# A change to a kernel

A Trainium2 kernel in raw Bass. Each change is traced through the code before it is run; then its result is given, and at the end why.

## The inputs

The reference program's inputs, by name, type and shape:

~~~text
x: float32 [625, 512]
src: int32 [20000]
dst: int32 [20000]
edge_type_3: int32 [20000]
node_type_3: int32 [625]
L0_gnn_W_rel: float32 [3, 512, 512]
L0_gnn_b_rel: float32 [3, 512]
L0_gnn_W_self: float32 [3, 512, 512]
L0_gnn_b_self: float32 [3, 512]
L0_ffn_ln_g: float32 [512]
L0_ffn_ln_b: float32 [512]
L0_ffn_wg_group: float32 [512, 4]
L0_ffn_wg_inner: float32 [4, 512, 8]
L0_ffn_W1: float32 [4, 8, 512, 64]
L0_ffn_b1: float32 [4, 8, 64]
L0_ffn_W2: float32 [4, 8, 64, 512]
L0_ffn_b2: float32 [4, 8, 512]
L0_ffn_gln_g: float32 [4, 512]
L0_ffn_gln_b: float32 [4, 512]
L1_gnn_W1l: float32 [512, 512]
L1_gnn_b1l: float32 [512]
L1_gnn_W1r: float32 [512, 512]
L1_gnn_W2l: float32 [512, 512]
L1_gnn_b2l: float32 [512]
L1_gnn_W2r: float32 [512, 512]
L1_gnn_ln1_w: float32 [512]
L1_gnn_ln1_b: float32 [512]
L1_gnn_ln2_w: float32 [512]
L1_gnn_ln2_b: float32 [512]
L1_ffn_ln_g: float32 [512]
L1_ffn_ln_b: float32 [512]
L1_ffn_w_r: float32 [8, 512]
L1_ffn_b_r: float32 [8]
L1_ffn_W1: float32 [8, 512, 2048]
L1_ffn_b1: float32 [8, 2048]
L1_ffn_W2: float32 [8, 2048, 512]
L1_ffn_b2: float32 [8, 512]
~~~

## The kernel

This version passes the check below. Parts that the changes do not touch are left out, as marked.

~~~python
from contextlib import ExitStack
import numpy as np
import concourse.bass as bass
from concourse import mybir
F32 = mybir.dt.float32
F32R = mybir.dt.float32r
F16 = mybir.dt.float16
I32 = mybir.dt.int32
U32 = mybir.dt.uint32
U16 = mybir.dt.uint16
ALU = mybir.AluOpType
ACT = mybir.ActivationFunctionType
AX = mybir.AxisListType
N = 625
D = 512
NT, TP = 5, 125
NP2 = N + 1
HALF = [(0, 314), (314, 312)]
KD = D // 128
E = 20000
ET = E // TP
UNR = 4
EG = ET // UNR
NR = 3
CW = NR * TP
SUB = [(0, 63), (63, 62)]
NS = NT * len(SUB)
FLAGS = [(0, 3), (3, 6), (6, 9), (9, 10)]
G0, E0 = 4, 8
NX = 8
DH = 2048
SLOTS = 256
NI = 12
# ... lines 34 to 36 left out
HU = 1024
STATIC = 36
# ... lines 39 to 58 stand in the diff
    if k < 6:
        return "work", WORK["SELF"] + 5 * (k - 2)
# ... lines 61 to 65 left out
def gnn_moe(nc, x_in, ids_in, ntype_in, rows_in, wstat, wmoe, gate_in, b1_0, b2_0, glnb_in,
            rb_in, b1_1, b2_1, out):
    with ExitStack() as ctx:
# ... lines 69 to 71 left out
        def sem(name):
            if name not in sems:
                sems[name] = ctx.enter_context(nc.semaphore(name))
            return sems[name]
        X = sb("X", [TP, NT, D])
        U = sb("U", [128, NT, D])
        Z = sb("Z", [128, NT, D])
        HB = sb("HB", [128, NT, D])
        rows = sb("rows", [TP, 6, D])
        raw = sb("raw", [128, RING, HU])
        wsp = sb("wsp", [128, RING, 2, HU], F32R)
        XT = sb("XT", [128, 2, KD, NP2], F32R)
# ... lines 84 to 89 left out
        ident = sb("ident", [128, 128])
        tri = sb("tri", [TP, TP], F16)
        ones = sb("ones", [128, 128], F32R)
# ... lines 93 to 98 left out
        mv = sb("mv", [TP, NT, 2])
        std = sb("std", [TP, NT])
        rs = sb("rs", [TP, NT])
# ... lines 102 to 106 left out
        p12 = sb("p12", [TP, NT, 5, 2])
# ... lines 108 to 120 left out
        gsl = sb("gsl", [TP, NT, 4])
        gcur = sb("gcur", [TP, NT, 2])
# ... lines 123 to 132 left out
        Y = big(TP, 0, 2, NR * NT, D)
# ... lines 134 to 144 left out
        XS = big(TP, 0, 2, NT, D)
        AT = big(TP, 2 * NT * D, 2, NT, NP2)
# ... lines 147 to 150 left out
        S = big(TP, o, NT, SLOTS)
# ... lines 152 to 154 left out
        ST = big(128, o, 2, N)
        o += 2 * N
        YS = big(128, o, 2, 2, D)
        assert o + 4 * D <= BIGW
        zf, uf, hf = flat(Z), flat(U), flat(HB)
# ... lines 160 to 171 left out
        gT = uf[0:8, 1256:1256 + NP2]
        bT = uf[0:8, 1882:1882 + D]
        i8 = hf[0:TP, 2000:2200].bitcast(U32).rearrange("p (a b n) -> p a b n", a=NT, b=5)
# ... lines 175 to 181 stand in the diff
        marked = uf[0:1, 0:800].rearrange("p (a c n) -> p a c n", a=2, c=NS)
        present = uf[0:1, 1024:1424].rearrange("p (c n) -> p c n", c=NS)
# ... lines 184 to 187 left out
        gsv = hf[0:TP, 1130:1170].rearrange("p (a n) -> p a n", a=NT)
        gw_raw = hf[:, 600:776].rearrange("p (a n) -> p a n", a=KD)
        mk = hf[:, 800:928]
# ... lines 191 to 195 left out
        s1 = hf[0:TP, 1250:1250 + NT * SLOTS].rearrange("p (a n) -> p a n", a=NT)
        hid = zf[:, 0:1024].rearrange("p (b c s) -> p b c s", b=2, c=2)
# ... lines 198 to 209 stand in the diff
        ln_std, ln_mom, ln_out = sem("ln_std"), sem("ln_moments"), sem("ln_out")
        xt_hi, y_hi, y_lo = sem("xt_hi"), sem("y_hi"), sem("y_lo")
        oh_ready, oh_used = sem("onehot_ready"), sem("onehot_used")
        ac_hi, ag_hi, ag_lo = sem("ac_hi"), sem("ag_hi"), sem("ag_lo")
        ex_in, ex_out = sem("exp_in"), sem("exp_out")
        gates_ready, gt_hi = sem("gates_ready"), sem("gates_t_hi")
        relu_done, f2_done, ht_hi, ht_lo = sem("relu_done"), sem("gated"), sem("ht_hi"), sem("ht_lo")
        xs_src, xs_hi, xs_lo = sem("xs_source"), sem("xs_hi"), sem("xs_lo")
# ... lines 218 to 227 stand in the diff
                                                  sem("ys_hi"), sem("ys_lo"))
        sc_full, sc_added = sem("scattered"), sem("scatter_added")
        out_done = sem("out_landed")
# ... lines 231 to 255 stand in the diff
            sp.wait_ge(out_done, 16)
        @block.gpsimd
        def _(pool):
            def io(o_, pattern, mul):
                pool.iota(o_, pattern, base=0, channel_multiplier=mul,
                          allow_small_or_imprecise_dtypes=True).then_inc(iotas, 1)
# ... lines 262 to 270 left out
            def lo(slot):
                pool.tensor_tensor(wsp[:, slot, 1, :], raw[:, slot, :],
                                   wsp[:, slot, 0, :].bitcast(F32), ALU.subtract).then_inc(weight_lo, 1)
            for n in range(STATIC):
                pool.wait_ge(weight_hi, n + 1)
                lo(n % RING)
            pool.wait_ge(rows_free, 4)
            io(siota, [[1, SLOTS]], 0)
            pool.wait_ge(items_ready, 1)
# ... lines 280 to 287 stand in the diff
                for r in range(n):
                    act.dma_start(rows[:, dst0 + r, :],
                                  rows_in[src0 + r:src0 + r + 1, :].partition_broadcast(TP)
                                  .rearrange("p a n -> p (a n)")).then_inc(sem_, 16)
            act.dma_start(gw_raw, gate_in).then_inc(small_in, 16)
            act.dma_start(nti[:, :], ntype_in).then_inc(small_in, 16)
            act.dma_start(b1c[:, :], b1_0).then_inc(small_in, 16)
# ... lines 295 to 298 left out
            def copy(dst, src, sem_):
                act.activation(dst, src, ACT.Copy).then_inc(sem_, 1)
            def hi_unit(k):
                if k >= STATIC // 2:
                    return
                for n in (2 * k, 2 * k + 1):
                    act.wait_ge(raw_in[n % RING], 16 * (n // RING + 1))
                    if k >= 2:
                        kind, v = unit_end(k - 2)
                        act.wait_ge(work_full if kind == "work" else acc_full, v)
                    copy(wsp[:, n % RING, 0, :], raw[:, n % RING, :], weight_hi)
            def norm(name):
                act.wait_ge(ln_mom, LN[name] + 1)
# ... lines 312 to 322 stand in the diff
                    copy(XS[:, 0, j, :], (U, U, Z)[s][0:TP, j, :], xs_hi)
# ... lines 324 to 330 left out
            def gate_exp(s):
                act.wait_ge(ex_in, s + 1)
                act.activation(ex[:, :, :], ex[:, :, :], ACT.Exp).then_inc(ex_out, 1)
# ... lines 334 to 409 left out
            norm("c2")
            norm("x3")
# ... lines 412 to 420 stand in the diff
                act.wait_ge(raw_in[k % RING], i * (16 * PER_ITEM // RING)
                            + 16 * ((STATIC + k) // RING + 1))
# ... lines 423 to 464 left out
        def _(pe):
            w = [0]
            a = [0]
            def work():
                k = w[0]
                if k >= 3:
                    pe.wait_ge(work_drained, k - 2)
                w[0] += 1
                return bank_w(k)
            def acc(j):
                if a[0] >= NT:
                    pe.wait_ge(acc_drained, a[0] - NT + 1)
                a[0] += 1
                return ps[j]
            def three(o_, terms, start, stop):
                last = None
                for n, (lh, ll, rh, rl) in enumerate(terms):
                    for m, (l, r) in enumerate([(lh, rh), (lh, rl), (ll, rh)]):
                        last = pe.matmul(o_, l, r, start=start and n == 0 and m == 0,
                                         stop=stop and n == len(terms) - 1 and m == 2)
                return last
            def weights(k):
# ... lines 487 to 501 stand in the diff
            def logits(name, c0, n):
                assert w[0] == WORK[name]
                for t0, tw in HALF:
                    three(work()[0:n, 0:tw],
                          [(gw[:, 0, kc, c0:c0 + n], gw[:, 1, kc, c0:c0 + n],
                            XT[:, 0, kc, t0:t0 + tw], XT[:, 1, kc, t0:t0 + tw])
                           for kc in range(KD)], True, True).then_inc(work_full, 1)
            def logits_back(name, src, n):
                assert w[0] == WORK[name]
                b = work()
                for j in range(NT):
                    last = pe.transpose(b[0:TP, n * j:n * j + n], src[0:n, TP * j:TP * j + TP],
                                        ident[0:n, 0:n])
# ... lines 515 to 522 stand in the diff
                for j in range(NT):
                    rows_by(work()[0:TP, :], XT, j, r).then_inc(work_full, 1)
# ... lines 525 to 543 left out
            for c in range(NT):
# ... lines 545 to 547 left out
                for h, (d0, dw) in enumerate(SUB):
# ... lines 549 to 552 left out
                    with pe.Fori(first, end) as it:
                        for u in range(UNR):
                            pe.wait_ge(oh_ready, before + it * UNR + (u + 1))
                            for j in range(NT):
                                last = pe.matmul(
# ... lines 558 to 561 left out
                            last.then_inc(oh_used, 1)
                for j in range(NT):
                    pe.matmul(ps[j][0:TP, 0:CW], zero[:, 0:TP], zero[:, 0:CW],
                              start=False, stop=True).then_inc(acc_full, 1)
# ... lines 566 to 577 stand in the diff
            logits("LI", 4, 32)
            pe.wait_ge(work_drained, WORK["LIB"])
            logits_back("LIB", logT[0], 32)
            pe.wait_ge(gates_ready, 1)
            for width, sl in ((32, None), (G0, 4)):
                for t0, t1 in PARTS:
                    b = work()
                    for j in range(t0, t1):
                        src = (gat[:, j, 0:4, :].rearrange("p a b -> p (a b)") if sl is None
                               else gat[:, j, 4, 0:G0])
                        last = pe.transpose(b[0:width, TP * (j - t0):TP * (j - t0 + 1)], src,
# ... lines 589 to 604 left out
            def second(g, k):
                weights(k)
                pe.wait_ge(ht_lo, 8 * (g + 1))
                for j in range(NT):
                    sl = slice(TP * j, TP * j + TP)
                    b = acc(j)[0:TP, :]
                    three(b, [(HT[:, g % 2, 0, cc, sl], HT[:, g % 2, 1, cc, sl], wpart(k, cc, 0),
                               wpart(k, cc, 1)) for cc in range(KD)], True, False)
                    three(b, [(IW[:, 0, sl], IW[:, 1, sl], B2[:, 0, g, :], B2[:, 1, g, :])],
                          False, True).then_inc(acc_full, 1)
            hidden(0, 6)
            hidden(1, 7)
            second(0, 8)
# ... lines 618 to 631 stand in the diff
                banks = [acc(j)[0:TP, :] for j in range(NT)]
# ... lines 633 to 635 left out
                if s == 0:
                    pe.wait_ge(at_lo, NT)
                    for c0, cw in HALF:
                        b = work()
                        for part in range(2):
                            for j in range(NT):
                                last = pe.matmul(b[:, 0:cw], ones[0:TP, :], AT[:, part, j, c0:c0 + cw],
# ... lines 643 to 652 left out
                pe.wait_ge(ag_lo, 2 * KD * (s + 1))
                for j in range(NT):
                    three(banks[j], [(AG[:, 0, kc, TP * j:TP * j + TP], AG[:, 1, kc, TP * j:TP * j + TP],
# ... lines 656 to 666 stand in the diff
            logits_back("LRB", logT[0], NX)
            pe.wait_ge(sel_ready, 1)
# ... lines 669 to 673 left out
            for j in range(NT):
                last = pe.matmul(b[:, 64:72], ones_h[:, :], sel16[:, j, :], start=j == 0, stop=j == NT - 1)
            last.then_inc(work_full, 1)
            for t0, t1 in PARTS:
                b = work()
                for j in range(t0, t1):
                    last = pe.transpose(b[0:NX, TP * (j - t0):TP * (j - t0 + 1)], gat[:, j, 0, :],
# ... lines 681 to 697 stand in the diff
                for dk in range(KD):
                    if dk >= 2:
                        pe.wait_ge(xc_lo, i * KD + (KD + dk - 1))
                    elif not isinstance(i, int):
                        pe.wait_ge(sc_added, i * NT + NT)
                    for j in range(NT):
                        for part in range(2):
                            last = pe.matmul(ps[6 + dk % 2][:, 0:SLOTS],
# ... lines 706 to 708 left out
            def scatter(i):
                pe.wait_ge(st_ready, i + 1)
                pe.wait_ge(ys_lo, i * 2 + 2)
                for j in range(NT):
                    if j >= 2:
                        pe.wait_ge(sc_added, i * NT + (j - 1))
                    for h in range(2):
                        for part in range(2):
                            last = pe.matmul(ps[6 + j % 2][0:TP, :], ST[:, h, TP * j:TP * j + TP],
                                             YS[:, part, h, :], start=h == 0 and part == 0,
                                             stop=h == 1 and part == 1)
                    last.then_inc(sc_full, 1)
# ... lines 721 to 727 stand in the diff
                        for f in range(2):
# ... lines 729 to 739 left out
                    else:
                        pe.wait_ge(hd_lo, i * 16 + (2 * q + 2))
                        for h in range(tiles):
                            hs = slice(128 * h, 128 * h + 128)
                            last = three(ps[h][:, :],
                                         [(HD[:, q % 2, 0, f, hs], HD[:, q % 2, 1, f, hs],
                                           wh[:, f, :], wl[:, f, :]) for f in range(2)], q == 0, q == 7)
                            if q == 7:
                                last.then_inc(o_full, 2 // tiles)
# ... lines 749 to 754 stand in the diff
                    item(i, 2)
# ... lines 756 to 759 left out
        def _(dve):
            steps = [0]
            def did(ins):
                ins.then_inc(step, 1)
                steps[0] += 1
            def settle():
                dve.wait_ge(step, steps[0])
            def minus(dst, src, hi, sem_=None):
                ins = dve.tensor_tensor(dst, src, hi.bitcast(F32), ALU.subtract)
                if sem_ is None:
                    did(ins)
                else:
                    ins.then_inc(sem_, 1)
            def stat(j, src):
                did(dve.bn_stats(stats[:, j, :], src[0:TP, j, :]))
            def moments(name):
                settle()
                for j in range(NT):
                    ins = dve.bn_aggr(mv[:, j, :], stats[:, j, :])
                    if j < NT - 1:
                        did(ins)
                ins.then_inc(ln_mom, 1)
                dve.wait_ge(ln_std, LN[name] + 1)
                did(dve.reciprocal(rs[:, :], std[:, :]))
                settle()
            def norm(name, src, dst, ready=0):
                for j in range(ready, NT):
                    stat(j, src)
                moments(name)
                for j in range(NT):
# ... lines 790 to 796 stand in the diff
                for j in range(NT):
                    did(dve.scalar_tensor_tensor(dst[0:TP, j, :], src[0:TP, j, :], mv[:, j, 0:1],
# ... lines 799 to 806 stand in the diff
                    dve.wait_ge(work_full, WORK[name] + q + 1)
                    dve.tensor_copy(to[:, c0:c0 + cw], bank_w(WORK[name] + q)[0:n, 0:cw]
                                    ).then_inc(work_drained, 1)
# ... lines 810 to 824 stand in the diff
                    for p in range(n):
# ... lines 826 to 843 left out
                for c, (o_, last) in enumerate(((gat, False), (eqt, True))):
# ... lines 845 to 850 left out
                    did(dve.tensor_tensor(o_[:, :, 0:n, :], o_[:, :, 0:n, :],
                                          p12[:, :, 0:n, c:c + 1].to_broadcast(shape), ALU.mult))
                settle()
# ... lines 854 to 867 stand in the diff
            did(dve.tensor_copy(etype, ids[:, 2, :]))
            dve.wait_ge(small_in, 80)
# ... lines 870 to 872 left out
            minus(gw[:, 1, :, :], gw_raw, gw[:, 0, :, :])
# ... lines 874 to 882 stand in the diff
            for t in range(1, NR):
                settle()
# ... lines 885 to 891 stand in the diff
            for n in range(NR * NT):
                k = WORK["Y"] + n
# ... lines 894 to 997 left out
            dve.nop().then_inc(rows_free, 1)
# ... lines 999 to 1007 stand in the diff
            dve.wait_ge(work_full, k + 1)
# ... lines 1009 to 1096 left out
            hidden(2)
            settle()
# ... lines 1099 to 1104 stand in the diff
                    weigh(g, j)
                settle()
                for j in range(NT):
# ... lines 1108 to 1120 stand in the diff
            transposed("T3")
            for j in range(NT):
                dve.wait_ge(xs_hi, j + 1)
# ... lines 1124 to 1138 left out
            def conv(s):
# ... lines 1140 to 1152 left out
                for j in range(NT):
                    n = ACC[("C1", "C2")[s]] + j
                    dve.wait_ge(acc_full, n + 1)
                    dve.tensor_tensor(Z[0:TP, j, :], ps[j][0:TP, :], rows[:, 3 * s, :],
                                      ALU.add).then_inc(acc_drained, 1)
# ... lines 1158 to 1167 stand in the diff
            transposed("T4")
            for j in range(NT):
                dve.wait_ge(xs_hi, NT + j + 1)
# ... lines 1171 to 1182 left out
            for j in range(NT):
                did(dve.scalar_tensor_tensor(X[:, j, :], Z[0:TP, j, :], rs[:, j:j + 1],
                                             X[:, j, :], ALU.mult, ALU.add))
            settle()
# ... lines 1187 to 1208 stand in the diff
                              rbt[:, :].unsqueeze(1).to_broadcast([TP, NT, NX]), ALU.add
# ... lines 1210 to 1217 stand in the diff
            did(dve.tensor_tensor(gsb, it, idxf[:, :, 0, 1:2].to_broadcast(shape), ALU.is_equal))
# ... lines 1219 to 1226 stand in the diff
            did(dve.tensor_scalar(cum[:, 1, :], b[:, 64:72], 0.5, None, ALU.is_gt))
            for lim in (SLOTS + 0.5, 2 * SLOTS + 0.5):
# ... lines 1229 to 1260 left out
            dve.tensor_copy(items[:, 0:NI], itf[:, :]).then_inc(items_ready, 1)
            did(dve.tensor_scalar(cbase, cbase, float(SLOTS), None, ALU.mult))
            settle()
            dve.tensor_tensor(gsv, b[0:TP, 0:40].rearrange("p (a b) -> p a b", a=NT),
# ... lines 1265 to 1303 stand in the diff
            def s_second(j):
                return dve.scalar_tensor_tensor(S[:, j, :], siota, gcur[:, j, 1:2], s1[:, j, :],
                                                ALU.is_equal, ALU.add)
            dve.wait_ge(iotas, 9)
            for j in range(NT):
                did(s_first(j))
            settle()
# ... lines 1311 to 1321 stand in the diff
                    dve.wait_ge(xc_hi, done + (dk + 1))
                    minus(XC[:, 1, dk, :], ps[6 + dk % 2][:, 0:SLOTS], XC[:, 0, dk, :], xc_lo)
            def scattered(i):
                for j in range(NT):
                    dve.wait_ge(sc_full, i * NT + (j + 1))
# ... lines 1327 to 1332 stand in the diff
                    ins.then_inc(loop, 1)
                def hidden_low(q):
                    for f in range(2):
                        n = 2 * q + f
                        dve.wait_ge(hd_hi, i * 16 + (n + 1))
# ... lines 1338 to 1347 stand in the diff
                    n += 1
# ... lines 1349 to 1352 left out
                    for c in range(2):
                        loop_did(dve.scalar_tensor_tensor(junk, R4[:, c, :], sid[:, h:h + 1],
                                                          R4[:, 2 + c, :], ALU.is_equal, ALU.mult,
                                                          accum_out=gs[:, h, c:c + 1]))
# ... lines 1357 to 1362 stand in the diff
                loop_did(dve.tensor_scalar(gcur[:, :, :], gcur[:, :, :], -float(SLOTS), None, ALU.add))
# ... lines 1364 to 1370 left out
                for j in range(NT):
# ... lines 1372 to 1377 stand in the diff
                for h in range(2):
                    dve.wait_ge(o_full, i * 2 + (h + 1))
                    dve.tensor_scalar(ysf[:, h, :], ps[h][:, :], gsum[:, h:h + 1], None,
                                      ALU.mult).then_inc(ys_done, 1)
# ... lines 1382 to 1408 left out
    rows = [a["L0_gnn_b_rel"], a["L0_gnn_b_self"], a["L0_ffn_ln_g"][None], a["L0_ffn_ln_b"][None],
            a["L0_ffn_gln_g"]]
# ... lines 1411 to 1429 left out
~~~

## The check

Each version is built for the chip and then run in the instruction-level simulator with its race detector on. The run must end, and the outputs must be finite and agree with the reference within bounds. A version can fail by a data race, a semaphore race, a deadlock, NaN or inf, wrong values, a read of memory that it has not written, or a refusal by the build. The simulator fills memory that was never written with NaN and refuses most reads of bytes that still belong to an earlier tile.

## Change 1, to the kernel above

~~~diff
--- before.py
+++ after.py
@@ -39,20 +39,27 @@
 PER_ITEM = 16
 RING = 4
 PARTS = [(0, 3), (3, 5)]
+SPAN = [(0, 313), (313, 312)]
 WORK, ACC = {}, {}
 _n = 0
-for _name, _uses in [("T0", 8), ("Y", 15), ("FLAG", 4), ("SELF", 15), ("AGG", 5), ("T1", 8), ("LG", 2), ("T2", 8),
-                     ("LGB", 1), ("LI", 2), ("LIB", 1), ("GT", 4), ("FF", 64), ("GB", 5), ("T3", 8),
-                     ("DEG", 2), ("AG1", 8), ("T4", 8), ("AG2", 8), ("T5", 8), ("LR", 2), ("LRB", 1), ("POS", 1),
-                     ("GX", 2), ("FB", 5), ("DG", 5), ("END", 0)]:
+for _name, _uses in [("T0", 5), ("Y", 15), ("FLAG", 4), ("SELF", 15), ("AGG", 5), ("T1", 5), ("LG", 2), ("T2", 5),
+                     ("LGB", 1), ("LI", 2), ("LIB", 1), ("GT", 4), ("FF", 64), ("GB", 5), ("T3", 5),
+                     ("DEG", 2), ("AG1", 8), ("T4", 5), ("AG2", 8), ("T5", 5), ("LR", 2), ("LRB", 1),
+                     ("POS", 1), ("GX", 2), ("DGT", 2), ("END", 0)]:
     WORK[_name] = _n
     _n += _uses
 _n = 0
-for _name, _uses in [("CNT", 25), ("MOE", 20), ("C1", 5), ("C2", 5), ("END", 0)]:
+for _name, _uses in [("CNT", 25), ("MOE", 20), ("C1", 5), ("C2", 5), ("FB", 5), ("DG", 8), ("END", 0)]:
     ACC[_name] = _n
     _n += _uses
 LN = {n: i for i, n in enumerate(["x0", "x1", "z", "g0", "g1", "g2", "g3", "x2", "c1", "c2", "x3", "w0"])}
 LN_OUT = {n: i for i, n in enumerate(["x0", "x1", "x2", "x3"])}
+def on_vector(k):
+    return k % 4 == 3
+def pool_lows(k):
+    return k + 1 - (k + 1) // 4
+def vector_lows(k):
+    return (k + 1) // 4
 def unit_end(k):
     if k < 3:
         return "work", WORK["Y"] + 5 * (k + 1)
@@ -175,7 +182,8 @@
         b2f = hf[0:32, 0:D]
         b2m = hf[0:32, D:2 * D]
         R4 = uf[:, 0:4 * N].rearrange("p (a n) -> p a n", a=4)
-        dg = [hf[0:TP, 500 * i:500 * i + 500].rearrange("p (a n) -> p a n", a=4) for i in range(2)]
+        g4T = hf[0:4, 0:N]
+        pick = zf[0:4, 0:512].rearrange("p (v n) -> p v n", v=4)
         gsb = hf[0:TP, 1040:1080].rearrange("p (a n) -> p a n", a=NT)
         eq1 = hf[0:TP, 1080:1120].rearrange("p (a n) -> p a n", a=NT)
         cbase = hf[0:128, 1120:1128]
@@ -198,12 +206,12 @@
         ysf = zf[:, 1024:2048].rearrange("p (a n) -> p a n", a=2)
         siota = rows[:, 5, 0:SLOTS]
         ps = [ctx.enter_context(nc.psum_tensor(f"bank{i}", [128, 512], F32)) for i in range(8)]
-        x_in_s, ids_in_s, small_in = sem("x_landed"), sem("ids_landed"), sem("small_landed")
+        x_in_s, ids_in_s, small_in = [sem(f"x_landed{j}") for j in range(NT)], sem("ids_landed"), sem("small_landed")
         rows_in_s = [sem(f"rows_landed{i}") for i in range(4)]
         bt_in = [sem(f"bias_rows_landed{i}") for i in range(2)]
         b2_in = sem("b2_landed")
         raw_in = [sem(f"raw_landed{i}") for i in range(RING)]
-        weight_hi, weight_lo = sem("weight_hi"), sem("weight_lo")
+        weight_hi, weight_lo, weight_lo_v = sem("weight_hi"), sem("weight_lo"), sem("weight_lo_by_vector")
         work_full, work_drained = sem("work_full"), sem("work_drained")
         acc_full, acc_drained = sem("acc_full"), sem("acc_drained")
         iotas, step = sem("iotas_made"), sem("vector_step")
@@ -218,10 +226,11 @@
         at_hi, at_lo = sem("at_hi"), sem("at_lo")
         flags_ready, spans_ready = sem("chunk_flags_ready"), sem("spans_ready")
         zeros_ready = sem("zeros_ready")
-        consts_ready, u_free, z_done = sem("constants_ready"), sem("u_free"), sem("z_done")
+        consts_ready, u_free, z_done, c1_done = (sem("constants_ready"), sem("u_free"), sem("z_done"),
+                                                 sem("conv1_normed"))
         rows_free = sem("rows_free")
-        sel_ready, diag_ready, items_ready = sem("sel_ready"), sem("diag_ready"), sem("items_ready")
-        route_ready, s_ready, st_ready = sem("route_ready"), sem("s_ready"), sem("st_ready")
+        sel_ready, gsl_ready, items_ready = sem("sel_ready"), sem("slots_ready"), sem("items_ready")
+        s_ready, st_ready = sem("s_ready"), sem("st_ready")
         xc_full, xc_hi, xc_lo = sem("xc_full"), sem("xc_hi"), sem("xc_lo")
         h_full, hid_done, hd_hi, hd_lo = sem("h_full"), sem("hid_done"), sem("hd_hi"), sem("hd_lo")
         w2_used, o_full, ys_done, ys_hi, ys_lo = (sem("w2_used"), sem("o_full"), sem("ys_done"),
@@ -231,25 +240,33 @@
         block = ctx.enter_context(nc.Block())
         def bank_w(k):
             return ps[5 + k % 3]
+        def blocks(k):
+            return bank_w(k)[:, 0:KD * TP].rearrange("p (a n) -> p a n", a=KD)
         @block.sync
         def _(sp):
-            sp.dma_start(X[:, :, :], x_in).then_inc(x_in_s, 16)
+            for j in range(NT):
+                sp.dma_start(X[:, j, :], x_in[:, j, :]).then_inc(x_in_s[j], 16)
             sp.dma_start(ids, ids_in).then_inc(ids_in_s, 16)
             for n in range(STATIC):
                 if n >= RING:
                     sp.wait_ge(weight_lo, n - RING + 1)
                 sp.dma_start(raw[:, n % RING, :], wstat[n]).then_inc(raw_in[n % RING], 16)
+            def slot_free(i, k):
+                if on_vector(k):
+                    sp.wait_ge(weight_lo_v, i * 4 + (1 + vector_lows(k - RING)))
+                else:
+                    sp.wait_ge(weight_lo, i * 12 + (STATIC + pool_lows(k - RING)))
             sp.wait_ge(items_ready, 1)
             n_items = sp.value_load(items[0:1, NI:NI + 1], min_val=1, max_val=NI)
             with sp.Fori(0, n_items) as i:
                 e = sp.value_load(items[0:1, bass.ds(i, 1)], min_val=0, max_val=NX - 1)
                 for k in range(PER_ITEM):
-                    sp.wait_ge(weight_lo, i * PER_ITEM + (STATIC + k - RING + 1))
+                    slot_free(i, k)
                     sp.dma_start(raw[:, k % RING, :],
                                  wmoe[bass.ds(e, 1), k].rearrange("a p n -> (a p) n")
                                  ).then_inc(raw_in[k % RING], 16)
             for k in range(RING):
-                sp.wait_ge(weight_lo, n_items * PER_ITEM + (STATIC + k - RING + 1))
+                slot_free(n_items, k)
                 sp.dma_start(raw[:, k, :], wmoe[0, k]).then_inc(raw_in[k], 16)
             sp.wait_ge(sc_added, n_items * NT + NT)
             sp.dma_start(out, X[:, :, :]).then_inc(out_done, 16)
@@ -280,8 +297,9 @@
             n_items = pool.value_load(items[0:1, NI:NI + 1], min_val=1, max_val=NI)
             with pool.Fori(0, n_items) as i:
                 for k in range(PER_ITEM):
-                    pool.wait_ge(weight_hi, i * PER_ITEM + (STATIC + k + 1))
-                    lo(k % RING)
+                    if not on_vector(k):
+                        pool.wait_ge(weight_hi, i * PER_ITEM + (STATIC + k + 1))
+                        lo(k % RING)
         @block.scalar
         def _(act):
             def rows_load(dst0, src0, n, sem_):
@@ -312,11 +330,9 @@
                 act.activation(std[:, :], mv[:, :, 1], ACT.Sqrt, bias=epst[:, 0:1]).then_inc(ln_std, 1)
             def transposed(name):
                 k = WORK[name]
-                for dk in range(KD):
-                    for a, b in PARTS:
-                        act.wait_ge(work_full, k + 1)
-                        copy(XT[:, 0, dk, TP * a:TP * b], bank_w(k)[:, 0:TP * (b - a)], xt_hi)
-                        k += 1
+                for j in range(NT):
+                    act.wait_ge(work_full, k + j + 1)
+                    copy(XT[:, 0, :, TP * j:TP * j + TP], blocks(k + j), xt_hi)
             def split_rows(s):
                 for j in range(NT):
                     act.wait_ge(xs_src, NT * s + j + 1)
@@ -412,9 +428,9 @@
             norm("w0")
             transposed("T5")
             split_rows(2)
-            gate_exp(1)
             act.wait_ge(u_free, 2)
             act.dma_start(bT, b2_1).then_inc(bt_in[1], 16)
+            gate_exp(1)
             act.wait_ge(items_ready, 1)
             act.wait_ge(work_drained, WORK["END"])
             def hi_item(i, k):
@@ -487,15 +503,15 @@
                 pe.wait_ge(weight_lo, 2 * k + 2)
             def wpart(k, kc, part, c0=0, cw=D):
                 return wsp[:, (2 * k) % RING + kc // 2, part, (kc % 2) * D + c0:(kc % 2) * D + c0 + cw]
-            def transpose(name, src):
+            def transpose(name, src, ready, before):
                 assert w[0] == WORK[name]
-                for dk in range(KD):
-                    for t0, t1 in PARTS:
-                        b = work()
-                        for j in range(t0, t1):
-                            last = pe.transpose(b[:, TP * (j - t0):TP * (j - t0 + 1)],
-                                                src[0:TP, j, 128 * dk:128 * dk + 128], ident[0:TP, 0:TP])
-                        last.then_inc(work_full, 1)
+                for j in range(NT):
+                    pe.wait_ge(ready, before + j + 1)
+                    b = work()
+                    for dk in range(KD):
+                        last = pe.transpose(b[:, TP * dk:TP * dk + TP],
+                                            src[0:TP, j, 128 * dk:128 * dk + 128], ident[0:TP, 0:TP])
+                    last.then_inc(work_full, 1)
             def rows_by(o_, src, j, k):
                 return three(o_, [(src[:, 0, kc, TP * j:TP * j + TP], src[:, 1, kc, TP * j:TP * j + TP],
                                    wpart(k, kc, 0), wpart(k, kc, 1)) for kc in range(KD)], True, True)
@@ -515,8 +531,7 @@
                 last.then_inc(work_full, 1)
             pe.nop().then_inc(oh_used, UNR + ET)
             pe.wait_ge(consts_ready, 1)
-            pe.wait_ge(ln_out, NT)
-            transpose("T0", U)
+            transpose("T0", U, ln_out, 0)
             pe.wait_ge(work_drained, WORK["Y"])
             for r in range(NR):
                 weights(r)
@@ -566,12 +581,10 @@
                 if c >= 1:
                     messages(c - 1)
             messages(NT - 1)
-            pe.wait_ge(ln_out, NT * (LN_OUT["x1"] + 1))
-            transpose("T1", U)
+            transpose("T1", U, ln_out, NT * LN_OUT["x1"])
             pe.wait_ge(work_drained, WORK["LG"])
             logits("LG", 0, G0)
-            pe.wait_ge(z_done, 1)
-            transpose("T2", Z)
+            transpose("T2", Z, z_done, 0)
             pe.wait_ge(work_drained, WORK["LG"] + 2)
             logits_back("LGB", logT[1], G0)
             pe.wait_ge(work_drained, WORK["LGB"])
@@ -618,14 +631,13 @@
             hidden(2, 9)
             second(1, 10)
             hidden(3, 11)
-            second(2, 12)
             pe.wait_ge(bt_in[0], 16)
             for j in range(NT):
                 pe.matmul(work()[0:TP, :], gT[0:G0, TP * j:TP * j + TP], bT[0:G0, :], start=True,
                           stop=True).then_inc(work_full, 1)
+            second(2, 12)
             second(3, 13)
-            pe.wait_ge(ln_out, NT * (LN_OUT["x2"] + 1))
-            transpose("T3", U)
+            transpose("T3", U, ln_out, NT * LN_OUT["x2"])
             def conv(s, k):
                 weights(k)
                 pe.wait_ge(work_drained, w[0])
@@ -656,11 +668,9 @@
                                       wpart(k + 1, kc, 0), wpart(k + 1, kc, 1))
                                      for kc in range(KD)], False, True).then_inc(acc_full, 1)
             conv(0, 14)
-            pe.wait_ge(xs_src, 2 * NT)
-            transpose("T4", U)
+            transpose("T4", U, xs_src, NT)
             conv(1, 16)
-            pe.wait_ge(xs_src, 3 * NT)
-            transpose("T5", Z)
+            transpose("T5", Z, xs_src, 2 * NT)
             pe.wait_ge(work_drained, WORK["LR"])
             logits("LR", 36, NX)
             pe.wait_ge(work_drained, WORK["LRB"])
@@ -681,17 +691,19 @@
                                         ident[0:TP, 0:TP])
                 last.then_inc(work_full, 1)
             pe.wait_ge(bt_in[1], 16)
-            pe.wait_ge(work_drained, WORK["FB"])
-            for j in range(NT):
-                pe.matmul(work()[0:TP, :], gT[:, TP * j:TP * j + TP], bT, start=True,
-                          stop=True).then_inc(work_full, 1)
-            for j in range(NT):
-                pe.wait_ge(diag_ready, j + 1)
-                pe.matmul(work()[:, 0:4 * TP], ones[0:TP, :].bitcast(F32), dg[j % 2].rearrange("p a n -> p (a n)"),
-                          start=True, stop=True).then_inc(work_full, 1)
-            assert w[0] == WORK["END"] and a[0] == ACC["END"]
+            pe.wait_ge(work_drained, WORK["DGT"])
+            for j in range(NT):
+                pe.matmul(acc(j)[0:TP, :], gT[:, TP * j:TP * j + TP], bT, start=True,
+                          stop=True).then_inc(acc_full, 1)
+            pe.wait_ge(gsl_ready, 1)
+            for t0, t1 in PARTS:
+                b = work()
+                for j in range(t0, t1):
+                    last = pe.transpose(b[0:4, TP * (j - t0):TP * (j - t0 + 1)], gsl[:, j, :],
+                                        ident[0:TP, 0:TP])
+                last.then_inc(work_full, 1)
+            assert w[0] == WORK["END"]
             pe.wait_ge(work_drained, WORK["END"])
-            pe.wait_ge(acc_drained, ACC["END"])
             n_items = pe.value_load(items[0:1, NI:NI + 1], min_val=1, max_val=NI)
             def gather(i):
                 pe.wait_ge(s_ready, i + 2)
@@ -721,7 +733,10 @@
             def item(i, tiles):
                 pe.wait_ge(xc_lo, i * KD + KD)
                 for m, (kind, q) in enumerate(ORDER):
-                    pe.wait_ge(weight_lo, i * PER_ITEM + (STATIC + m + 1))
+                    if on_vector(m):
+                        pe.wait_ge(weight_lo_v, i * 4 + (1 + vector_lows(m)))
+                    else:
+                        pe.wait_ge(weight_lo, i * 12 + (STATIC + pool_lows(m)))
                     wh = wsp[:, m % RING, 0, :].rearrange("p (a n) -> p a n", a=KD if kind == "h" else 2)
                     wl = wsp[:, m % RING, 1, :].rearrange("p (a n) -> p a n", a=KD if kind == "h" else 2)
                     if kind == "h":
@@ -749,6 +764,13 @@
                         if q < 7:
                             last.then_inc(w2_used, 1)
             gather(-1)
+            for q, (c0, cw) in enumerate(2 * SPAN):
+                for v in (2 * (q // 2), 2 * (q // 2) + 1):
+                    b = acc(a[0] % NT)
+                    pe.matmul(b[:, 0:cw], pick[:, v, :], g4T[:, c0:c0 + cw], start=True,
+                              stop=True).then_inc(acc_full, 1)
+            assert a[0] == ACC["END"]
+            pe.wait_ge(acc_drained, ACC["END"])
             with pe.Fori(0, n_items) as i:
                 wide = pe.value_load(items[0:1, bass.ds(i + (NI + 1), 1)], min_val=0, max_val=1)
                 with pe.If(wide > 0):
@@ -790,7 +812,7 @@
                     dve.tensor_scalar(dst[0:TP, j, :], src[0:TP, j, :], mv[:, j, 0:1], rs[:, j:j + 1],
                                       ALU.subtract, ALU.mult).then_inc(ln_out, 1)
                 dve.wait_ge(ln_out, NT * (LN_OUT[name] + 1))
-            def norm_rows(name, src, dst, weight, bias, ready=0):
+            def norm_rows(name, src, dst, weight, bias, ready, done):
                 for j in range(ready, NT):
                     stat(j, src)
                 moments(name)
@@ -799,8 +821,8 @@
                                                  weight, ALU.subtract, ALU.mult))
                 settle()
                 for j in range(NT):
-                    did(dve.scalar_tensor_tensor(dst[0:TP, j, :], dst[0:TP, j, :], rs[:, j:j + 1],
-                                                 bias(j), ALU.mult, ALU.add))
+                    dve.scalar_tensor_tensor(dst[0:TP, j, :], dst[0:TP, j, :], rs[:, j:j + 1],
+                                             bias, ALU.mult, ALU.add).then_inc(done, 1)
             def logits(name, to):
                 n = to.shape[0]
                 for q, (c0, cw) in enumerate(HALF):
@@ -810,15 +832,12 @@
             xt_n = [0]
             def transposed(name):
                 k = WORK[name]
-                for dk in range(KD):
-                    for t0, t1 in PARTS:
-                        xt_n[0] += 1
-                        dve.wait_ge(work_full, k + 1)
-                        dve.wait_ge(xt_hi, xt_n[0])
-                        sl = slice(TP * t0, TP * t1)
-                        minus(XT[:, 1, dk, sl], bank_w(k)[:, 0:TP * (t1 - t0)], XT[:, 0, dk, sl],
-                              work_drained)
-                        k += 1
+                for j in range(NT):
+                    xt_n[0] += 1
+                    dve.wait_ge(work_full, k + j + 1)
+                    dve.wait_ge(xt_hi, xt_n[0])
+                    sl = slice(TP * j, TP * j + TP)
+                    minus(XT[:, 1, :, sl], blocks(k + j), XT[:, 0, :, sl], work_drained)
             def gates(n, s):
                 settle()
                 for j in range(NT):
@@ -854,14 +873,22 @@
                 did(dve.tensor_tensor(gat[:, :, 0:n, :], gat[:, :, 0:n, :], eqt[:, :, 0:n, :], ALU.add))
                 settle()
             dve.nop().then_inc(oh_ready, ET)
-            dve.wait_ge(iotas, 8)
-            did(dve.tensor_scalar(ident[:, :], mk[:, :], 0.0, None, ALU.is_equal))
             did(dve.memset(ones[:, :].bitcast(F32), 1.0))
-            did(dve.tensor_scalar(tri[:, :], mk[0:TP, 0:TP], 0.0, None, ALU.is_gt))
             did(dve.memset(ones_h[:, :], 1.0))
             did(dve.memset(epst[:, :], EPS))
             did(dve.memset(tot[:, :, N:NP2], 0))
             did(dve.memset(LGT[:, :, 4, 4:8], NEG))
+            dve.wait_ge(iotas, 1)
+            did(dve.tensor_scalar(ident[:, :], mk, 0.0, None, ALU.is_equal))
+            did(dve.tensor_scalar(tri[:, :], mk[0:TP, 0:TP], 0.0, None, ALU.is_gt))
+            settle()
+            dve.nop().then_inc(consts_ready, 1)
+            for j in range(NT):
+                dve.wait_ge(x_in_s[j], 16)
+                stat(j, X)
+            norm("x0", X, U, NT)
+            transposed("T0")
+            dve.wait_ge(iotas, 8)
             dve.wait_ge(ids_in_s, 16)
             did(dve.tensor_copy(es, ids[:, 0, :]))
             did(dve.tensor_copy(ek, ids[:, 1, :]))
@@ -874,9 +901,6 @@
             for t in range(NR):
                 did(dve.tensor_scalar(mask[:, t, :], ntf[:, :], float(t), None, ALU.is_equal))
             settle()
-            dve.nop().then_inc(consts_ready, 1)
-            dve.wait_ge(x_in_s, 16)
-            norm("x0", X, U)
             dve.wait_ge(rows_in_s[0], 96)
             for j in range(NT):
                 did(dve.tensor_scalar(HB[0:TP, j, :], rows[:, 3, :], mask[:, 0, j:j + 1], None, ALU.mult))
@@ -885,7 +909,6 @@
                 for j in range(NT):
                     did(dve.scalar_tensor_tensor(HB[0:TP, j, :], rows[:, 3 + t, :], mask[:, t, j:j + 1],
                                                  HB[0:TP, j, :], ALU.mult, ALU.add))
-            transposed("T0")
             def y_low(n):
                 dve.wait_ge(y_hi, n + 1)
                 minus(Y[:, 1, n, :], ytmp[n % 3], Y[:, 0, n, :], y_lo)
@@ -999,9 +1022,7 @@
             norm("x1", X, U, NT - 1)
             transposed("T1")
             dve.wait_ge(rows_in_s[1], 96)
-            norm_rows("z", U, Z, rows[:, 0, :], lambda j: rows[:, 1, :])
-            settle()
-            dve.nop().then_inc(z_done, 1)
+            norm_rows("z", U, Z, rows[:, 0, :], rows[:, 1, :], 0, z_done)
             logits("LG", logT[1])
             transposed("T2")
             k = WORK["LGB"]
@@ -1099,6 +1120,11 @@
             group(1)
             hidden(3)
             settle()
+            for j in range(NT):
+                k = WORK["GB"] + j
+                dve.wait_ge(work_full, k + 1)
+                dve.tensor_tensor(X[:, j, :], bank_w(k)[0:TP, :], X[:, j, :], ALU.add).then_inc(work_drained, 1)
+            dve.wait_ge(work_drained, WORK["GB"] + NT)
             for g in (2, 3):
                 group(g)
                 for j in range(NT):
@@ -1108,13 +1134,6 @@
                     did(dve.scalar_tensor_tensor(X[:, j, :], HB[0:TP, j, :], ga[:, j:j + 1],
                                                  X[:, j, :], ALU.mult, ALU.add))
                 settle()
-                if g == 2:
-                    for j in range(NT):
-                        k = WORK["GB"] + j
-                        dve.wait_ge(work_full, k + 1)
-                        dve.tensor_tensor(X[:, j, :], bank_w(k)[0:TP, :], X[:, j, :],
-                                          ALU.add).then_inc(work_drained, 1)
-                    dve.wait_ge(work_drained, WORK["GB"] + NT)
             dve.nop().then_inc(rows_free, 1)
             norm("x2", X, U)
             dve.nop().then_inc(xs_src, NT)
@@ -1158,10 +1177,10 @@
                     dve.wait_ge(acc_drained, n + 1)
                     stat(j, Z)
             conv(0)
-            norm_rows("c1", Z, Z, rows[:, 1, :], lambda j: rows[:, 2, :], NT)
-            settle()
+            norm_rows("c1", Z, Z, rows[:, 1, :], rows[:, 2, :], NT, c1_done)
             dve.nop().then_inc(rows_free, 1)
             for j in range(NT):
+                dve.wait_ge(c1_done, j + 1)
                 dve.scalar_tensor_tensor(U[0:TP, j, :], Z[0:TP, j, :], 0.0, U[0:TP, j, :],
                                          ALU.max, ALU.add).then_inc(xs_src, 1)
             dve.wait_ge(xs_src, 2 * NT)
@@ -1187,22 +1206,17 @@
             norm("x3", X, U)
             for j in range(NT):
                 stat(j, U)
-            moments("w0")
             dve.wait_ge(rows_in_s[3], 32)
-            for j in range(NT):
-                did(dve.scalar_tensor_tensor(Z[0:TP, j, :], U[0:TP, j, :], mv[:, j, 0:1],
-                                             rows[:, 0, :], ALU.subtract, ALU.mult))
-            settle()
-            for j in range(NT):
-                dve.scalar_tensor_tensor(Z[0:TP, j, :], Z[0:TP, j, :], rs[:, j:j + 1],
-                                         rows[:, 1, :], ALU.mult, ALU.add).then_inc(xs_src, 1)
-            dve.wait_ge(xs_src, 3 * NT)
+            norm_rows("w0", U, Z, rows[:, 0, :], rows[:, 1, :], NT, xs_src)
             dve.nop().then_inc(rows_free, 1)
             transposed("T5")
+            for j in range(NT):
+                did(dve.tensor_tensor(X[:, j, :], X[:, j, :], U[0:TP, j, :], ALU.add))
             logits("LR", logT[0][0:NX])
-            for j in range(NT):
-                dve.wait_ge(xs_hi, 2 * NT + j + 1)
-                minus(XS[:, 1, j, :], Z[0:TP, j, :], XS[:, 0, j, :], xs_lo)
+            settle()
+            dve.nop().then_inc(u_free, 1)
+            did(dve.memset(ST.bitcast(F32), 0.0))
+            dve.memset(YS.bitcast(F32), 0.0).then_inc(ys_lo, 2)
             k = WORK["LRB"]
             dve.wait_ge(work_full, k + 1)
             dve.tensor_tensor(LGT[:, :, 0, :], bank_w(k)[0:TP, 0:40].rearrange("p (a b) -> p a b", a=NT),
@@ -1210,8 +1224,6 @@
                               ).then_inc(work_drained, 1)
             dve.wait_ge(work_drained, k + 1)
             gates(1, 1)
-            for j in range(NT):
-                did(dve.tensor_tensor(X[:, j, :], X[:, j, :], U[0:TP, j, :], ALU.add))
             shape = [TP, NT, NX]
             it = iota[:, 0:8].unsqueeze(1).to_broadcast(shape)
             did(dve.tensor_tensor(eq1, it, idxf[:, :, 0, 0:1].to_broadcast(shape), ALU.is_equal))
@@ -1219,8 +1231,11 @@
             settle()
             did(dve.tensor_tensor(sel16, eq1, gsb, ALU.add))
             settle()
-            dve.nop().then_inc(u_free, 1)
             dve.nop().then_inc(sel_ready, 1)
+            for j in range(NT):
+                dve.wait_ge(xs_hi, 2 * NT + j + 1)
+                minus(XS[:, 1, j, :], Z[0:TP, j, :], XS[:, 0, j, :], xs_lo)
+            did(dve.tensor_copy(pick, ident[0:4, 0:4].unsqueeze(2).to_broadcast([4, 4, 128])))
             k = WORK["POS"]
             dve.wait_ge(work_full, k + 1)
             b = bank_w(k)
@@ -1265,39 +1280,28 @@
                               cbase[0:TP, :].unsqueeze(1).to_broadcast(shape), ALU.add
                               ).then_inc(work_drained, 1)
             dve.wait_ge(work_drained, k + 1)
-            did(dve.tensor_tensor(eq1, eq1, gsv, ALU.mult))
-            did(dve.tensor_tensor(gsb, gsb, gsv, ALU.mult))
-            settle()
-            did(dve.tensor_reduce(gsl[:, :, 0], eq1, AX.X, ALU.add))
-            did(dve.tensor_reduce(gsl[:, :, 1], gsb, AX.X, ALU.add))
-            did(dve.tensor_copy(gsl[:, :, 2:4], p12[:, :, 0, :]))
-            settle()
-            did(dve.tensor_copy(gcur[:, :, :], gsl[:, :, 0:2]))
             for n in range(2):
                 k = WORK["GX"] + n
                 t0, t1 = PARTS[n]
                 dve.wait_ge(work_full, k + 1)
                 dve.tensor_copy(gT[:, TP * t0:TP * t1], bank_w(k)[0:NX, 0:TP * (t1 - t0)]
                                 ).then_inc(work_drained, 1)
-            for j in range(NT):
-                k = WORK["FB"] + j
+            did(dve.tensor_tensor(eq1, eq1, gsv, ALU.mult))
+            did(dve.tensor_tensor(gsb, gsb, gsv, ALU.mult))
+            settle()
+            did(dve.tensor_reduce(gsl[:, :, 0], eq1, AX.X, ALU.add))
+            did(dve.tensor_reduce(gsl[:, :, 1], gsb, AX.X, ALU.add))
+            did(dve.tensor_copy(gsl[:, :, 2:4], p12[:, :, 0, :]))
+            settle()
+            did(dve.tensor_copy(gcur[:, :, :], gsl[:, :, 0:2]))
+            settle()
+            dve.nop().then_inc(gsl_ready, 1)
+            for n in range(2):
+                k = WORK["DGT"] + n
+                t0, t1 = PARTS[n]
                 dve.wait_ge(work_full, k + 1)
-                dve.tensor_tensor(X[:, j, :], bank_w(k)[0:TP, :], X[:, j, :], ALU.add
-                                  ).then_inc(work_drained, 1)
-            for j in range(NT):
-                k = WORK["DG"] + j
-                if j >= 2:
-                    dve.wait_ge(work_full, k - 1)
-                for v in range(4):
-                    ins = dve.tensor_scalar(dg[j % 2][:, v, :], ident[0:TP, 0:TP], gsl[:, j, v:v + 1],
-                                            None, ALU.mult)
-                ins.then_inc(diag_ready, 1)
-                dve.wait_ge(work_full, k + 1)
-                dve.tensor_copy(R4[:, :, TP * j:TP * j + TP],
-                                bank_w(k)[:, 0:4 * TP].rearrange("p (a n) -> p a n", a=4)
+                dve.tensor_copy(g4T[:, TP * t0:TP * t1], bank_w(k)[0:4, 0:TP * (t1 - t0)]
                                 ).then_inc(work_drained, 1)
-            dve.wait_ge(work_drained, WORK["END"])
-            settle()
             loop = sem("item_step")
             def s_first(j):
                 return dve.tensor_scalar(s1[:, j, :], siota, gcur[:, j, 0:1], None, ALU.is_equal)
@@ -1311,11 +1315,11 @@
             for j in range(NT):
                 ins = s_second(j)
             ins.then_inc(s_ready, 1)
-            did(dve.memset(ps[1][:, :], 0.0))
-            did(dve.memset(ST.bitcast(F32), 0.0))
-            dve.memset(YS.bitcast(F32), 0.0).then_inc(ys_lo, 2)
-            settle()
-            dve.nop().then_inc(st_ready, 1)
+            for j in range(NT):
+                n = ACC["FB"] + j
+                dve.wait_ge(acc_full, n + 1)
+                dve.tensor_tensor(X[:, j, :], ps[j][0:TP, :], X[:, j, :], ALU.add).then_inc(acc_drained, 1)
+            dve.wait_ge(acc_drained, ACC["FB"] + NT)
             def gathered(done):
                 for dk in range(KD):
                     dve.wait_ge(xc_full, done + (dk + 1))
@@ -1327,6 +1331,18 @@
                     dve.tensor_tensor(X[:, j, :], ps[6 + j % 2][0:TP, :], X[:, j, :],
                                       ALU.add).then_inc(sc_added, 1)
             gathered(0)
+            n = ACC["DG"]
+            for q, (c0, cw) in enumerate(2 * SPAN):
+                for v in (2 * (q // 2), 2 * (q // 2) + 1):
+                    dve.wait_ge(acc_full, n + 1)
+                    dve.tensor_copy(R4[:, v, c0:c0 + cw], ps[n % NT][:, 0:cw]).then_inc(acc_drained, 1)
+                    n += 1
+            dve.wait_ge(acc_drained, ACC["END"])
+            did(dve.memset(ps[1][:, :], 0.0))
+            settle()
+            dve.nop().then_inc(st_ready, 1)
+            dve.wait_ge(weight_lo, STATIC)
+            dve.nop().then_inc(weight_lo_v, 1)
             n_items = dve.value_load(items[0:1, NI:NI + 1], min_val=1, max_val=NI)
             with dve.Fori(0, n_items) as i:
                 def loop_did(ins):
@@ -1338,10 +1354,15 @@
                         minus(HD[:, q % 2, 1, f, :], hid[:, q % 2, f, :], HD[:, q % 2, 0, f, :], hd_lo)
                 def at(n):
                     dve.wait_ge(loop, i * CHAIN + n)
+                def weight_low(k):
+                    dve.wait_ge(weight_hi, i * PER_ITEM + (STATIC + k + 1))
+                    minus(wsp[:, k % RING, 1, :], raw[:, k % RING, :], wsp[:, k % RING, 0, :], weight_lo_v)
+                weight_low(3)
                 hidden_low(0)
                 hidden_low(1)
                 scattered(i)
                 hidden_low(2)
+                weight_low(7)
                 n = 0
                 for h in range(2):
                     loop_did(dve.tensor_scalar(stmp, R4[:, 0, :], sid[:, h:h + 1], None, ALU.is_equal))
@@ -1357,6 +1378,8 @@
                         n += 1
                         at(n)
                     hidden_low(3 + h)
+                    if h == 1:
+                        weight_low(11)
                 dve.tensor_tensor(gsum[:, :], gs[:, :, 0], gs[:, :, 1], ALU.add).then_inc(st_ready, 1)
                 loop_did(dve.tensor_scalar(sid[:, :], sid[:, :], float(SLOTS), None, ALU.add))
                 n += 1
@@ -1372,6 +1395,7 @@
                     ins = s_second(j)
                 ins.then_inc(s_ready, 1)
                 hidden_low(6)
+                weight_low(15)
                 hidden_low(7)
                 gathered(i * KD + KD)
                 dve.wait_ge(st_ready, i + 2)
~~~

### Trace

1. Hunks in order.
- Tables: T0..T5 go from 8 to 5 uses. FB moves to ACC (5). DG becomes ACC (8). DGT is WORK (2). `on_vector`, `pool_lows`, `vector_lows` and `SPAN` are new.
- Aliases: `dg` is removed; `g4T = hf[0:4, 0:N]` and `pick = zf[0:4, 0:512]` are added.
- Semaphores: five `x_landed{j}`, `weight_lo_v`, `c1_done`, `gsl_ready`; `diag_ready` and `route_ready` are gone.
- SP: X loads per j; `slot_free`. Pool: skips k = 3, 7, 11, 15.
- ACT: `transposed` per j; the bT load precedes `gate_exp(1)`.
- PE: transposes per j with a wait each; GB before `second(2)`; FB on acc banks; DGT transposes; DG matmuls after `gather(-1)`; new weight waits.
- DVE: T0 moved before the ids work; `norm_rows` takes `done`; GB add earlier; tail reordered; ST/YS memsets earlier; ps[1] memset later; `weight_low` in the loop.

2. Transposes. PE writes `b[:, TP*dk:...]` for dk = 0..3, columns 0..499, 2000 bytes, inside one 2 KiB bank. ACT copies `blocks(k + j)` [128,4,125] to `XT[:, 0, :, 125j:125j+125]`, and DVE subtracts the same shape after `xt_hi`. Five units match five uses on all three engines. Are old XT readers done when ACT overwrites? The PE readers are earlier matmuls, and the Trainium skill's TensorE page has matmuls complete in program order, so `work_full` of the new block covers them. The bank is reused after `work_drained` k-2, which the DVE gives after `xt_hi`.

3. Ready counts. T1: ln_out 5+j+1. T3: 10+j+1. T4: xs_src 5+j+1. T5: 10+j+1. Producers of xs_src are nop +5 at x2, five adds at c1 and five at w0, so 15 in total. T2 uses z_done 1..5. All the counts match.

4. The `settle()` after `norm_rows` is gone for z and c1. Does a following nop free rows too early? After c1, `dve.nop().then_inc(rows_free, 1)` may fire while the last ops still read `rows[:, 2, :]`. The next load is counted by `rows_in_s[3], 32`, two rows, and w0 reads rows 0 and 1. The c1 reads of row 1 were settled. The ACT line with the destination is left out, but two rows for rows 0 and 1 fit. After w0 the in-flight read is row 1, while Pool's `siota` is row 5. Disjoint. For z, T2's `work_full` needs every z_done before rows_free. `U = max(Z)+U` waits `c1_done, j + 1`. The DVE reads of Z after w0 wait `xs_hi`, which ACT gives after xs_src.

5. Start. `mk` is read after `iotas, 1`. Is it the first iota? Lines 262 to 270 are left out, so this cannot be settled on the page. The first settle covers ident, tri, ones and epst before `consts_ready`. gw, masks and es come later, but a settle precedes the first later work_drained that the LG logits need. x0 stats wait `x_in_s[j]`, one semaphore per DMA, so no two loads share a count. ids scratch aliases of U, if any, are in omitted lines.

6. GB. WORK order FF(64), GB(5), T3 agrees with PE: `hidden(3)`, GB, `second(2)`. DVE waits GB after hidden(3) and settle, then group(2). GB needs bt_in[0] and work banks drained by DVE hidden(3) and, for its last two units, by DVE's own GB adds; no acc dependence enters. X is settled before and waited after. The ACT line issuing the first bT load is left out.

7. w0 to POS. `X += U` is followed by LR, settle, then `u_free`; so U has no reader when ACT loads bT at uf 1882:2394. T4 finished long before. ACT now waits u_free 2 before ex_in 2, and DVE gives them in that order. The ST/YS memset follows `logits("LR")`, which waited for PE past conv(1), so AT readers are finished. XS is at 0:5120; the start of o is omitted. ys_lo += 2 still comes before the scatter wait of 2.

8. `pick` overwrites Z[0:4,0,0:512]. Z readers: PE T5 (DVE passed its work_full), ACT split (`xs_hi` 15 waited), and DVE's own subtraction, issued earlier on a strict FIFO and only reading. Later `hid` writes follow PE hidden matmuls, which come after the DG matmuls. Whether scratch of lines 1229 to 1260 sits there is not printed.

9. Broadcast values. g4T[v, node] = gsl[node, v]. pick[p,v,n] = ident[p,v], so K=4, M=128 gives g4T[v] on all 128 partitions. `2 * SPAN` gives q=0,1 with v=0,1 and q=2,3 with v=2,3: eight tiles, 313 and 312 columns, covering 0..624. Both operands are F32, as in the removed product. R4 overlaps gT and bT; its first write waits acc_full 61, after FB's matmuls.

10. Acc counts. FB = 55, DG = 60, END = 68. FB a=55..59 waits drained 51..55, on banks 0..4. DG a=60 waits 56, which DVE gives before `gathered(0)`. PE runs gather(-1) first; that needs s_ready 1, already given before the FB adds. DG a=65 waits 61, the DVE copy of n=60. `ps[n % NT]` gives 0,1,2,3,4,0,1,2, matching `acc(a[0] % NT)`. No cycle.

11. ps[1] memset now falls after PE may pass `acc_drained, END`. Can PE write ps[1] first? The printed writer of `ps[h]` waits `hd_lo, i*16 + 2q+2`, first 2; DVE gives it in `hidden_low(0)`, after memset and settle. Ordered. The hidden-product banks are in left-out lines, but ps[h] are open accumulators.

12. Split low parts. pool_lows: k=0→1, 2→3, 4→4, 14→12; vector_lows: 3→1, 15→4. Per item 12 and 4. SP, i=0: k=0 waits 36-2=34 (needs 33), k=1 35, k=2 36, k=3 waits v≥1, from the nop after `weight_lo, STATIC`. k=4 waits 37; k=7 waits v≥2. For i=1, k=0 waits 46, Pool's k=12; k=3 waits 5, DVE's k=15. After the loop the same forms hold with n_items. PE m=3 waits v≥2, its own low part.

13. Loop deadlock question. DVE: low 3, hidden 0,1, scatter, hidden 2, low 7, hidden 3,4, low 11, ..., hidden 6, low 15, hidden 7. Low 7 needs ACT's hi 7, which needs PE past unit 3. ORDER is not printed. With alternating h/o and a lead of one, unit 3 is h2 and needs hidden 0 and low 3. Unit 7 is h4, needing hidden 2 and low 7. Unit 11 is h6, needing hidden 4, before low 15. With a lead of two, unit 7 is o2, after hidden 2. Unit 15 needs hidden 7, and low 15 only needs unit 11 done. wsp and raw reuse stays ordered: DVE writes after weight_hi, ACT wrote hi after PE's old use, SP refills after low.

14. Weighing. No printed access is unordered, all counts close, and operands are legal: fp32 elementwise in SBUF, PSUM reads by DVE or ACT. The riskiest new accesses are the ps[1] memset, closed by the `hd_lo` wait behind `hidden_low(0)`, and `mk` at iotas 1, whose order is unseen. The forecast is a pass, with residual risk in omitted aliases and the iota order.

Verdict before the run: it passes the check (chance of passing: 77 in 100).

### Result

The version failed with a data race.

~~~text
RaceCondition: Single-core race (core 0)
WRITE(Z) without proper synchronization with prior op READ(Z) which is DVE instruction #1138, but this WRITE is only synchronized with DVE instructions through #1137.
Prior Instruction I-8058 : DVE TensorTensor wait:S[xs_hi]>=11 out=[dt.float32r@BIG_set+2560:[[19110, 125], [1, 512]]] in=[dt.float32@Z_set:[[2560, 125], [1, 512]], dt.float32@BIG_set:[[19110, 125], [1, 512]]] op=AluOpType.subtract  update:S[xs_lo]++1
Current Instruction I-8067 : DVE TensorCopy out=[dt.float32@Z_set:[[2560, 4], [1, 512]]] in=[dt.float32@ident_set:[[128, 4], [1, 4], [0, 128]]]  update:S[vector_step]++1
~~~

## Trying a fix

Instruction I-8067 is the `pick` copy: it writes `zf[0:4, 0:512]`, which is `Z[0:4, 0, :]`. I-8058 is the `minus` for j = 0, since `xs_hi>=11` is 2 * 5 + 0 + 1; it reads `Z[0:TP, 0, :]`. It increments `xs_lo`, and no printed DVE wait between it and the new `pick` line covers its completion. The last `settle()`, before `sel_ready`, precedes the subtractions. Step 8 saw this pair and trusted queue order, which does not make a read finish before a later write. This repair places `pick` behind a later completed DVE operation. Beside the `gcur` copy it follows settles for work issued after all five subtractions, and the next `settle()` still finishes `pick` before `gsl_ready`. A wait on `xs_lo` would rest on counts in left-out lines. No other printed instance was found.

~~~diff
--- before.py
+++ after.py
@@ -1236,5 +1236,4 @@
                 dve.wait_ge(xs_hi, 2 * NT + j + 1)
                 minus(XS[:, 1, j, :], Z[0:TP, j, :], XS[:, 0, j, :], xs_lo)
-            did(dve.tensor_copy(pick, ident[0:4, 0:4].unsqueeze(2).to_broadcast([4, 4, 128])))
             k = WORK["POS"]
             dve.wait_ge(work_full, k + 1)
@@ -1295,4 +1294,5 @@
             settle()
             did(dve.tensor_copy(gcur[:, :, :], gsl[:, :, 0:2]))
+            did(dve.tensor_copy(pick, ident[0:4, 0:4].unsqueeze(2).to_broadcast([4, 4, 128])))
             settle()
             dve.nop().then_inc(gsl_ready, 1)
~~~

The settles before the new place wait for operations issued after the five subtractions, so the read of Z is complete when `pick` writes. `pick` remains one `did`, and `settle()` precedes `gsl_ready`, which PE awaits before the DG products. No semaphore total changes. The move could overwrite scratch from a left-out line, though the copied items and routing values are already consumed. A later fault hidden by this stop is the larger risk; a pass is likely. Chance of passing: 77 in 100.

The patched version passed the check.

The run confirms that the later place orders `pick` behind the reads of Z; it was not run on a chip. The patch cures the fault: the write now follows settles on later DVE operations. It gives up issuing `pick` before POS; on the printed lines, any place between the `settle()` after the `cbase` scaling and the one before `gsl_ready` would serve. The forecast's "routing values are already consumed" is false of `gsl` and `gcur`, both read later.

## Why change 1 failed

The rule that decides the case comes from the message: under this checker, issue order on DVE does not order a later compute operation's write after an earlier compute operation's read. Some wait or an explicit drain must cover the read: a wait on the semaphore that the read increments, on one that a later DVE compute operation increments, or on one that another engine raises after such a wait; the passing run bears out the second form. A `settle()` placed directly behind the subtractions would wait only for operations issued before them.

On a chip harm is unlikely (not run): the Trainium skill's PSUM page calls the VectorE queue strict FIFO, and four subtractions stand between the pair. Its VectorE page measures a stale read after a write, which one intervening op removes; this pair is a write after a read.

The kernel before the change had these subtractions but no `pick` writing Z behind them.

The trace in hindsight. Step 8 went wrong. It met the exact pair and closed it with "DVE's own subtraction, issued earlier on a strict FIFO and only reading". That took issue order for completion order, and assumed that an unfinished read cannot conflict with a later write.

The printed code showed the gap. The subtractions pass `xs_lo` as `sem_`, so `did` does not count them, and the copy was the next DVE operation after them. The code elsewhere puts `settle()` or a `wait_ge` on the increments of its own ops before it reuses bytes, as `dve.wait_ge(xs_src, 2 * NT)` does.

Step 14's "No printed access is unordered" falls with it, and its choice of the ps[1] memset and `mk` as the riskiest accesses passed over `pick`. The counts in steps 10 and 12 hold on recount: 51 to 55, 56 and 61, and 34, 35, 36, 46. Step 13 rests on an assumed ORDER and shows nothing firm about deadlock, though the patched version shows no hang.

To carry over. When a change lays a new buffer over bytes that a compute operation of the same engine has just read, find a wait or an explicit drain before the first write that covers those reads: a wait on the semaphore they increment, on one that a later compute operation of that engine increments, or on one that another engine raises after such a wait. Under this checker neither the queue's order nor a settle that counts only earlier operations replaces it between two compute operations of that engine.
